# A change to a kernel

A Trainium2 kernel in raw Bass for eight cores. Each change is traced through the code before it is run; then its result is given, and at the end why.

## The inputs

From the reference program:

~~~python
kernel_name = 'mk_macaron_d1_jaxref_1024_b3c9ea'
~~~

The reference program's inputs, by name, type and shape, before any split over the cores:

~~~text
L0_attn_x: float32 [8, 2048, 1024]
L0_attn_w_qkv: float32 [3072, 1024]
L0_attn_b_qkv: float32 [3072]
L0_attn_w_out: float32 [1024, 1024]
L0_attn_b_out: float32 [1024]
L0_ffn_wqkv: float32 [2, 1024, 1536]
L0_ffn_q_scale: float32 [2, 64]
L0_ffn_k_scale: float32 [2, 64]
L0_ffn_wo: float32 [2, 512, 1024]
L0_ffn_ln_g: float32 [2, 1024]
L0_ffn_ln_b: float32 [2, 1024]
L0_ffn_w1: float32 [2, 1024, 5460]
L0_ffn_b1: float32 [2, 5460]
L0_ffn_w2: float32 [2, 2730, 1024]
L0_ffn_b2: float32 [2, 1024]
~~~

## The kernel

This version passes the check below. Parts that the changes do not touch are left out, as marked.

~~~python
import numpy as np
import ml_dtypes
from contextlib import ExitStack
import concourse.bass as bass
import concourse.mybir as mybir
from concourse.bass_utils import run_bass_kernel_spmd
F32 = mybir.dt.float32
BF16 = mybir.dt.bfloat16
AF = mybir.ActivationFunctionType
ALU = mybir.AluOpType
AX = mybir.AxisListType
BF = ml_dtypes.bfloat16
T = 2048
D = 1024
NT = 16
NF = 8
# ... lines 17 to 19 left out
HID = 2730
NH = 22
# ... lines 22 to 24 left out
ST_LN0 = 0
ST_RES = 5
ST_LIN = 6
ST_LN2 = 7
ST_FIN = 12
def st_attn(cl):
    return (1 if cl < 2 else 4) + 2 * cl
def st_mlp(cl):
    return st_attn(cl) + 1
def rot_tables():
# ... lines 35 to 41 left out
    scale = base[None, :] ** power[:, None]
# ... lines 43 to 61 left out
def mask_t_lin():
    k = np.arange(128)[:, None]
    q = np.arange(128)[None, :]
# ... lines 65 to 70 stand in the diff
    def __init__(self, nc, base, tag):
        self.nc, self.off, self.tag = nc, base, tag
    def put(self, name, shape, dtype):
        size = int(np.prod(shape[1:])) * np.dtype(mybir.dt.np(dtype)).itemsize
        t = self.nc.alloc_sbuf_tensor_at(f"{self.tag}_{name}", list(shape), dtype, offset=self.off)
        self.off += (size + 31) & ~31
        return t
SEMS = """const cpp cmask b1z
# ... lines 79 to 85 stand in the diff
    def __init__(self):
        self.es = ExitStack()
# ... lines 88 to 97 left out
    def din(self, name, shape, dtype):
        return self.nc.dram_tensor(name, list(shape), dtype, kind="ExternalInput").ap()
    def declare(self):
# ... lines 101 to 112 left out
        self.fw1 = self.din("fw1", [2, 1024, 5460], F32)
        self.fb1 = self.din("fb1", [2, 5460], F32)
        self.fw2 = self.din("fw2", [2, 2730, 1024], F32)
        self.fb2 = self.din("fb2", [2, 1024], F32)
        self.c_ident = self.din("c_ident", [128, 128], BF16)
        self.c_identf = self.din("c_identf", [128, 128], F32)
        self.c_maskf = self.din("c_maskf", [128, 640], BF16)
        self.c_maskl = self.din("c_maskl", [128, 128], BF16)
# ... lines 121 to 126 stand in the diff
        base = (nc.sbuf_base + 31) & ~31
        p = Region(nc, base, "c")
        self.X = p.put("X", [128, NT * D], F32)
        self.ident = p.put("ident", [128, 128], BF16)
        self.identf = p.put("identf", [128, 128], F32)
        self.maskf = p.put("maskf", [128, 640], BF16)
        self.maskl = p.put("maskl", [128, 128], BF16)
        self.onesb = p.put("onesb", [1, 128], BF16)
        self.lg_pp = p.put("lg", [128, 16], F32)
# ... lines 136 to 142 stand in the diff
        self.eps5, self.nhalf, self.tiny = (self.cc[:, i:i + 1] for i in range(3))
# ... lines 144 to 149 stand in the diff
        self.cs = a.put("cs", [128, NT * 64], BF16)
        self.cq = a.put("cq", [128, 4, NT * 64], BF16)
        self.qsb = a.put("qsb", [128, 4, 64], BF16)
        self.qsrow = a.put("qsrow", [1, 128], BF16)
        self.xs = a.put("xs", [128, 2, NF, 129], BF16)
        self.cast = a.put("cast", [128, 2, D], BF16)
# ... lines 156 to 163 left out
        self.c1 = a.put("c1", [128, 2, 512], F32)
        self.c2 = a.put("c2", [128, 2, 512], F32)
# ... lines 166 to 184 stand in the diff
        self.S = q.put("S", [128, 2, 520], F32)
        self.Sb = q.put("Sb", [128, 2, 520], BF16)
# ... lines 187 to 190 left out
        self.ln1 = q.put("ln1", [128, NF, QN * 128], BF16)
        self.lncast = q.put("lncast", [128, 2, D], BF16)
        self.wst = q.put("wst", [128, 1024], BF16)
        self.wt = q.put("wt", [128, NF, 512], BF16)
# ... lines 195 to 203 left out
        for r in (n, a, m, q):
            if r.off > nc.sbuf_top:
                raise MemoryError(f"{r.tag} ends at {r.off}")
        self.PT = es.enter_context(nc.psum_tensor("PT", [128, 1024], BF16))
        self.PS = es.enter_context(nc.psum_tensor("PS", [128, 3584], F32))
        bank = [self.PS[:, 512 * i:512 * (i + 1)] for i in range(7)]
# ... lines 210 to 224 stand in the diff
    def xt(self, t):
        return self.X[:, t * D:(t + 1) * D]
    def sp(self, e):
        s = self.sems
        e.dma_start(out=self.ident[:], in_=self.c_ident).then_inc(s["cmask"], 16)
# ... lines 230 to 236 stand in the diff
        for cl in range(4):
            if cl == 2:
# ... lines 239 to 242 left out
            self.wait_stage(e, st_attn(cl))
            for i in range(4):
# ... lines 245 to 256 stand in the diff
        for t in range(NT):
            if t >= 3:
                e.wait_ge(s["fin"], n * NT + t - 2)
            e.dma_start(out=self.xio[:, t % 3, :], in_=src[t * 128:(t + 1) * 128, :]).then_inc(s[f"xio{t % 3}"], 16)
# ... lines 261 to 263 left out
    def pool(self, e):
        nc, s = self.nc, self.sems
        e.wait_ge(s["b1z"], 2)
        with nc.allow_non_contiguous_dma("small"):
# ... lines 268 to 279 stand in the diff
            self.pool_attn(e, cl)
            self.pool_mlp(e, cl)
    def pool_attn(self, e, cl):
        s, l = self.sems, cl % 2
        self.wait_stage(e, st_attn(cl))
        for f in range(NF):
# ... lines 286 to 288 left out
        e.dma_start(out=self.qsrow[:, 0:64], in_=self.fqs[l].unsqueeze(0)).then_inc(s["qsr"], 16)
        e.dma_start(out=self.qsrow[:, 64:128], in_=self.fks[l].unsqueeze(0)).then_inc(s["qsr"], 16)
        for t in range(NT):
            g = cl * NT + t
            for qi in range(2):
# ... lines 294 to 297 left out
                c1v = self.c1[:, qi, :].rearrange("p (h u) -> p h u", u=64)
                tc = self.cq[:, 2 * qi, t * 64:(t + 1) * 64].unsqueeze(1).broadcast_to([128, 8, 64])
# ... lines 300 to 332 stand in the diff
        e.dma_start(out=self.abrow[:], in_=self.ab_qkv.unsqueeze(0)).then_inc(s["abr"], 16)
        e.dma_start(out=self.aorow[:], in_=self.ab_out.unsqueeze(0)).then_inc(s["aor"], 16)
        for qr in range(4):
# ... lines 336 to 340 left out
            for i in range(NF):
                w = qr * NF + i
# ... lines 343 to 345 left out
    def pe(self, e):
        s = self.sems
        e.wait_ge(s["cmask"], 64)
        e.wait_ge(s["const"], 1)
        for cl in range(4):
# ... lines 351 to 354 left out
    def pe_attn(self, e, cl):
        s = self.sems
        PT, ident = self.PT, self.ident
# ... lines 358 to 361 left out
        for t in range(NT):
# ... lines 363 to 372 left out
            else:
                e.wait_ge(s["res"], 2 * g)
            for gi, (reg, done) in enumerate(((self.pq, "q"), (self.pk, "k"), (self.pv, "v"))):
                for fc in range(NF):
                    off = 1 if fc < 4 else 0
# ... lines 378 to 407 left out
            for c in range(4):
                i = e.transpose(PT[:, c * 128:(c + 1) * 128], self.otm[:, ts, c * 128:(c + 1) * 128], ident[:])
# ... lines 410 to 413 left out
            for oh, reg in enumerate((self.pq, self.pk)):
                for c in range(4):
                    i = e.matmul(reg, self.ofm[:, ts, c * 128:(c + 1) * 128], self.wo[:, c, oh * 512:(oh + 1) * 512],
# ... lines 417 to 473 stand in the diff
        e.wait_ge(s["abr"], 16)
        e.wait_ge(s["aor"], 16)
        for qr in range(4):
            for tt in range(QN):
                n = qr * QN + tt
                e.wait_ge(s["lnout"], NT + n + 1)
                if tt:
                    e.wait_ge(s["ln1"], n)
                for fc in range(NF):
                    i = e.transpose(PT[:, fc * 128:(fc + 1) * 128], self.lncast[:, tt % 2, fc * 128:(fc + 1) * 128], ident[:])
# ... lines 484 to 515 left out
            for tt in range(QN):
                tg, ts = qr * QN + tt, tt % 2
                if tt == 0:
                    e.wait_ge(s["l_wo"], (qr + 1) * NF)
# ... lines 520 to 550 left out
                for oh in range(2):
                    for fc in range(NF):
                        e.matmul(self.ds[oh], self.lofm[:, fc * 128:(fc + 1) * 128], self.woT[:, fc, oh * 512:(oh + 1) * 512],
                                 start=(fc == 0), stop=False)
                    e.matmul(self.ds[oh], self.onesb[:], self.aorow[0:1, oh * 512:(oh + 1) * 512],
                             start=False, stop=True).then_inc(s["l_out"], 1)
    def dve(self, e):
        s = self.sems
        self.nch = 0
        e.memset(self.b1a_pp[:], 0.0).then_inc(s["b1z"], 1)
        e.memset(self.b1g_pp[:], 0.0).then_inc(s["b1z"], 1)
        e.memset(self.eps5, 1e-5)
        e.memset(self.nhalf, -0.5)
# ... lines 564 to 573 stand in the diff
                self.dve_lin(e)
                for t in range(NT):
# ... lines 576 to 580 left out
    def chain(self, e, ins):
        self.nch += 1
        ins.then_inc(self.sems["vch"], 1)
        e.wait_ge(self.sems["vch"], self.nch)
# ... lines 585 to 587 left out
    def dve_ln(self, e, n, src, dst):
        s = self.sems
        sc, qc, nm, rs = self.ln_cols(n)
        e.wait_ge(s["lnsq"], n + 1)
        e.reduce_sum(qc, self.scr[:], axis=AX.X).then_inc(s["lnred"], 1)
        self.chain(e, e.reduce_sum(sc, src, axis=AX.X))
        self.chain(e, e.tensor_scalar(nm, sc, -1.0 / D, None, ALU.mult))
        self.chain(e, e.tensor_mul(rs, nm, nm))
        e.scalar_tensor_tensor(qc, qc, 1.0 / D, rs, ALU.mult, ALU.subtract).then_inc(s["lnvar"], 1)
        e.wait_ge(s["lnrs"], n + 1)
        i = e.tensor_scalar(dst, src, nm, rs, ALU.add, ALU.mult)
        i.then_inc(s["lnout"], 1)
        return i
    def dve_res(self, e, n):
        s = self.sems
# ... lines 603 to 606 left out
    def dve_attn(self, e, cl):
        s = self.sems
        PT = self.PT
# ... lines 610 to 618 left out
        for i4 in range(4):
            e.wait_ge(s["cst"], 16 * (cl * 4 + i4 + 1))
# ... lines 621 to 623 left out
            e.tensor_tensor(ov, tv, qv, ALU.mult).then_inc(s["mkt"], 1)
# ... lines 625 to 627 left out
        for t in range(NT):
# ... lines 629 to 647 left out
            for qi, reg in enumerate((self.pq, self.pk)):
                if g:
                    e.wait_ge(s["c1"], 2 * g - 1 + qi)
                e.tensor_tensor(self.qn[:, qi, :].rearrange("p (h u) -> p h u", u=64),
                                reg.rearrange("p (h u) -> p h u", u=64),
                                rss[:, qi * 8:qi * 8 + 8].unsqueeze(2).broadcast_to([128, 8, 64]), ALU.mult).then_inc(s["qn"], 1)
            for qi in range(2):
# ... lines 655 to 660 left out
                e.tensor_tensor(c2v[:, :, 32:64], qnv[:, :, 0:32], ts1, ALU.mult).then_inc(s["c2"], 1)
            for qi, (dst, tr, done) in enumerate(((self.qf[:, ts, :], "qT", "qf"), (self.kf[:, t % 6, :], "kT", "kf"))):
# ... lines 663 to 666 left out
                e.tensor_copy(dst, PT[:, qi * 512:(qi + 1) * 512]).then_inc(s[done], 1)
            for h in range(FH):
# ... lines 669 to 671 left out
                e.reduce_max(self.stat[:, acol:acol + 1], self.sreg[h % 2][:, 0:m * 128], axis=AX.X, negate=True).then_inc(s["mx"], 1)
                e.wait_ge(s["pT"], hh + 1)
                e.tensor_tensor(self.at[:, h % 2, 0:m * 128], PT[:, 0:m * 128], self.maskf[:, (5 - m) * 128:640],
                                ALU.mult).then_inc(s["at"], 1)
# ... lines 676 to 678 left out
            e.tensor_copy(self.ofm[:, ts, :], PT[:, 0:512]).then_inc(s["ofm"], 1)
            for oh, reg in enumerate((self.pq, self.pk)):
                e.wait_ge(s["wo_mm"], 2 * g + oh + 1)
                xo = self.X[:, t * D + oh * 512:t * D + (oh + 1) * 512]
# ... lines 683 to 752 stand in the diff
        e.memset(self.S[:, 1, :], 0.0)
        e.memset(self.Sb[:, 1, :], 0.0).then_inc(s["l_Sb"], 1)
        for i4 in range(QN):
            e.memset(self.v1l[:, i4, :].rearrange("p (h u) -> p h u", u=65)[:, :, 64:65], 1.0)
        for qr in range(4):
            for tt in range(QN):
# ... lines 759 to 761 left out
                e.tensor_copy(self.ln1[:, :, tt * 128:(tt + 1) * 128],
                              PT[:].rearrange("p (cc u) -> p cc u", u=128)).then_inc(s["ln1"], 1)
            for og in range(6):
                for i4 in range(4):
# ... lines 766 to 769 left out
                    e.tensor_copy(self.wt[:, :, i4 * 128:(i4 + 1) * 128],
                                  PT[:].rearrange("p (cc u) -> p cc u", u=128)).then_inc(s["lw"], 1)
                for tt in range(QN):
# ... lines 773 to 775 left out
                    if og < 4:
# ... lines 777 to 779 left out
                        dst = self.qtm if og < 2 else self.ktm
                        e.scalar_tensor_tensor(dst[:, tt, (og % 2) * 512:(og % 2) * 512 + 512], ps, 0.0, self.eexp[:],
                                               ALU.max, ALU.add).then_inc(s["l_qk"], 1)
# ... lines 783 to 786 left out
            for i8 in range(NF):
                e.wait_ge(s["l_woT"], qr * NF + i8 + 1)
                e.tensor_copy(self.woT[:, :, i8 * 128:(i8 + 1) * 128],
                              PT[:].rearrange("p (cc u) -> p cc u", u=128)).then_inc(s["l_wo"], 1)
            for tt in range(QN):
                tg, ts = qr * QN + tt, tt % 2
                e.wait_ge(s["lqT"], tg + 1)
                e.tensor_copy(self.lqf[:, ts, :], PT[:]).then_inc(s["lqf"], 1)
                e.wait_ge(s["lkT"], tg + 1)
                e.tensor_copy(self.lkf[:, ts, :], PT[:]).then_inc(s["lkf"], 1)
                So, Sn = (tg + 1) % 2, tg % 2
                for h in range(LH):
                    hh, nq = tg * LH + h, h % 2
                    e.wait_ge(s["l_at"], hh + 1)
                    e.tensor_tensor(self.lat[:, h % 3, :], self.atr[h % 3], self.maskl[:], ALU.mult).then_inc(s["l_atm"], 1)
                    e.wait_ge(s["l_av"], hh + 1)
                    e.tensor_scalar(self.nrc[:, nq * 2:nq * 2 + 1], self.lav[nq][:, 64:65], 1e-6, None, ALU.add).then_inc(s["l_nr"], 1)
# ... lines 804 to 806 left out
                for hf in range(2):
                    e.tensor_tensor(self.S[:, Sn, hf * 260:hf * 260 + 260], self.ds[hf][:, 0:260],
                                    self.S[:, So, hf * 260:hf * 260 + 260], ALU.add).then_inc(s["l_S"], 1)
# ... lines 810 to 814 left out
                e.tensor_copy(self.lofm[:], PT[:]).then_inc(s["l_ofm"], 1)
                for oh in range(2):
                    e.wait_ge(s["l_out"], 2 * tg + oh + 1)
                    xo = self.X[:, tg * D + oh * 512:tg * D + (oh + 1) * 512]
                    i = e.tensor_tensor(xo, self.ds[oh], xo, ALU.add)
                    i.then_inc(s["l_res"], 1)
    def act(self, e):
        s = self.sems
# ... lines 823 to 825 left out
        for cl in range(4):
# ... lines 827 to 832 left out
    def act_ln(self, e, n, src, ready):
        s = self.sems
        sc, qc, nm, rs = self.ln_cols(n)
# ... lines 836 to 838 left out
        e.activation(self.scr[:], src, AF.Square).then_inc(s["lnsq"], 1)
        e.wait_ge(s["lnvar"], n + 1)
        e.activation(sc, qc, AF.Ln, bias=self.eps5).then_inc(s["lnln"], 1)
        e.wait_ge(s["lnln"], n + 1)
        e.activation(rs, sc, AF.Exp, scale=self.nhalf).then_inc(s["lnrs"], 1)
    def act_attn(self, e, cl):
        s = self.sems
        self.wait_stage(e, st_attn(cl))
        for t in range(NT):
# ... lines 848 to 855 left out
            e.activation(rss[:, 16:32], rss[:, 0:16], AF.Ln, bias=self.tiny).then_inc(s["rln"], 1)
            e.wait_ge(s["rln"], g + 1)
            e.activation(rss[:, 0:16], rss[:, 16:32], AF.Exp, scale=self.nhalf).then_inc(s["rn"], 1)
            for h in range(FH):
# ... lines 860 to 862 left out
                e.activation(self.ex[:, h % 2, 0:m * 128], self.sreg[h % 2][:, 0:m * 128], AF.Exp,
                             bias=self.stat[:, acol:acol + 1]).then_inc(s["ex"], 1)
                e.wait_ge(s["rc"], hh + 1)
                e.activation(self.otm[:, ts, h * 64:(h + 1) * 64], self.avr[h % 2][:, 0:64], AF.Copy,
# ... lines 867 to 897 stand in the diff
        for qr in range(4):
            for tt in range(QN):
                self.act_ln(e, NT + qr * QN + tt, self.xt(qr * QN + tt), self.stage_end(ST_LIN))
            for k in range(qr * 16, qr * 16 + 16):
                e.wait_ge(s["l_emin"], k + 1)
                e.activation(self.eexp[:], self.emin[:], AF.Exp).then_inc(s["l_eexp"], 1)
            for tg in range(qr * QN, qr * QN + QN):
                for h in range(LH):
                    hh, nq = tg * LH + h, h % 2
                    e.wait_ge(s["l_rc"], hh + 1)
                    e.activation(self.lotm[:, h * 64:(h + 1) * 64], self.lav[nq][:, 0:64], AF.Copy,
                                 scale=self.nrc[:, nq * 2 + 1:nq * 2 + 2]).then_inc(s["l_otm"], 1)
# ... lines 910 to 914 left out
def kernel(L0_attn_x, L0_attn_w_qkv, L0_attn_b_qkv, L0_attn_w_out, L0_attn_b_out,
# ... lines 916 to 946 left out
    res = run_bass_kernel_spmd(mk.nc, in_maps, core_ids=list(range(8)))
    return np.stack([res.results[c]["y"] for c in range(8)], axis=0)
~~~

## The check

Each version is built for the chip and then run in the instruction-level simulator with its race detector on. The run must end, and the outputs must be finite and agree with the reference within bounds. A version can fail by a data race, a semaphore race, a deadlock, NaN or inf, wrong values, a read of memory that it has not written, or a refusal by the build. The simulator fills memory that was never written with NaN and refuses most reads of bytes that still belong to an earlier tile. The race detector takes semaphore waits and drains, with what follows from them, as order. Queue order serves between TensorE's matmuls and transposes, except in the row-tile case below; on another engine it does not order a compute instruction's write after an earlier compute instruction's read, whatever the distance. It also counts as data races, when nothing orders them, two engines on one PSUM bank and 32-partition quadrant, reads included; two matmuls from different row tiles of one tiling mode into one bank and quadrant; and two Pool instructions in which different Q7 cores both read or both write the same 16 partitions, the cores being counted from each operand's start partition. A wait on an engine's compute instruction covers its earlier compute instructions. Most reads of SBUF or PSUM bytes last written under another tensor's name are refused, padding included.

## Change 1, to the kernel above

~~~diff
--- before.py
+++ after.py
@@ -65,6 +65,12 @@
     return (k <= q).astype(np.float32).astype(BF)
 def wj_of(j):
     return min(128, HID - 128 * j)
+W1B = 4
+UNITS = [(j, 0) for j in range(3)] + [(j, 1) for j in range(3)] + [(j, th) for j in range(3, NH) for th in range(2)]
+NU = len(UNITS)
+LN_TILE = {1: (2, 0), 2: (2, 2), 4: (3, 0), 5: (3, 2)}
+def unit_end(nw):
+    return nw // NH * NU + UNITS.index((nw % NH, 1)) + 1
 def ktiles(t):
     return list(range(max(0, t - 4), t + 1))
 class Region:
@@ -79,7 +85,7 @@
 xio0 xio1 xio2 lnsq lnred lnvar lnln lnrs lnout spill yout
 wqkv wo qsr cst qsp qscp mkt cast xs_T xs q k v sq ssq rln rn qn c1 c2 qpb qT qf kT kf
 sc mx ex pT at av rc otm oT ofm wo_mm res
-m_sq m_sum sh m_cm m_ln m_rs m_mr mrsh nrm nT ln2 w1_0 w1_1 pa pg abf gelu h2 w2 w2mm w2t tb m_res bnd
+m_st m_sh0 m_sh1 m_sh2 m_sh3 m_var m_ln m_rs nrmA nrmB nT ln2d ln2a bnd w1_0 w1_1 w1_2 w1_3 w2 mm1 gelu h2 mm2 m_res b2in b2hi b2lo b2out
 abr aor l_sz lT ln1 lw_T lw l_p l_emin l_eexp l_qk wst l_woT l_wo l_wst2 lqT lqf lkT lkf l_at l_atm l_av l_nr l_rc l_otm l_ds l_S l_Sb l_oT l_ofm l_out l_res
 vch x1in fin""".split()
 class MK:
@@ -121,6 +127,7 @@
         self.c_tabs = [self.din(n, [128, NT * 64], BF16) for n in ("c_csq", "c_sxq", "c_csk", "c_sxk")]
         self.y = nc.dram_tensor("y", [T, D], F32, kind="ExternalOutput").ap()
         self.x2_spill = nc.dram_tensor("x2spill", [T, D], F32, kind="Internal").ap()
+        self.b2hl = nc.dram_tensor("b2hl", [2, 2, D], BF16, kind="Internal").ap()
         self.sems = {n: self.es.enter_context(nc.semaphore("s_" + n)) for n in SEMS}
     def place(self):
         nc, es = self.nc, self.es
@@ -136,7 +143,6 @@
         self.lb_pp = p.put("lb", [128, 16], F32)
         self.b1a_pp = p.put("b1a", [128, 2 * NH], F32)
         self.b1g_pp = p.put("b1g", [128, 2 * NH], F32)
-        self.b2_pp = p.put("b2", [128, 16], F32)
         self.stat = p.put("stat", [128, 128], F32)
         self.scr = p.put("scr", [128, 1024], F32)
         self.cc = p.put("cc", [128, 4], F32)
@@ -144,6 +150,8 @@
         work = p.off
         n = Region(nc, work, "n")
         self.xio = n.put("xio", [128, 3, D], F32)
+        self.b2f = n.put("b2f", [2, D], F32)
+        self.b2h = n.put("b2h", [2, 2, D], BF16)
         a = Region(nc, work, "a")
         self.wqkv = a.put("wqkv", [128, NF, 1536], BF16)
         self.wo = a.put("wo", [128, 4, 1024], BF16)
@@ -166,19 +174,18 @@
         self.rn = a.put("rn", [128, 4, 32], F32)
         self.qpb = a.put("qpb", [128, 2, 512], BF16)
         m = Region(nc, work, "m")
-        self.st2 = m.put("st2", [128, 64], F32)
-        self.sh2 = m.put("sh2", [128, 32], F32)
-        self.cm = m.put("cm", [128, 32], F32)
-        self.mr = m.put("mr", [128, 64], F32)
-        self.nrm = m.put("nrm", [128, 2, D], BF16)
+        self.Q = m.put("Q", [128, 4, NT, 2], F32)
+        self.bst = m.put("bst", [128, 2, 12], F32)
+        self.mu = m.put("mu", [128, 4, 8], F32)
+        self.rs = m.put("rs", [128, 4, 8], F32)
+        self.dif = m.put("dif", [128, 4, 8], F32)
+        self.nrm = m.put("nrm", [128, 4, D], BF16)
         self.ln2 = m.put("ln2", [128, NF, 1025], BF16)
         self.bnd = m.put("bnd", [128, NF, 1], BF16)
         self.h2 = m.put("h2", [128, NH, 1024], BF16)
-        self.w1b = m.put("w1b", [128, 2, NF, 256], BF16)
-        self.abf = m.put("abf", [128, 2, 512], BF16)
-        self.gbf = m.put("gbf", [128, 2, 512], BF16)
-        self.wof = m.put("wof", [128, NH, 128], BF16)
-        self.w2t = m.put("w2t", [128, 1024], F32)
+        self.w2b = m.put("w2b", [128, NH, 1024], BF16)
+        self.w1b = m.put("w1b", [128, W1B, NF, 256], BF16)
+        self.gbf = m.put("gbf", [128, 3, 512], BF16)
         q = Region(nc, work, "l")
         self.abrow = q.put("abrow", [1, 3072], BF16)
         self.aorow = q.put("aorow", [1, 1024], BF16)
@@ -210,15 +217,16 @@
         self.sreg = [self.PS[:, 0:640], self.PS[:, 1024:1664]]
         self.pq, self.pk, self.pv = bank[4], bank[5], bank[6]
         self.avr = [self.pv[:, 0:65], self.pq[:, 0:65]]
-        self.pa, self.pg = bank[0:2], bank[2:4]
+        self.pa, self.pg = bank[0:3], bank[3:6]
+        self.pt2 = [self.PT, bank[6].bitcast(BF16)]
         self.lp = bank[0:3]
         self.ds = bank[0:2]
         self.atr = [b[:, 0:128] for b in bank[2:5]]
         self.lav = [b[:, 0:65] for b in bank[5:7]]
     def stage_end(self, k):
-        return {ST_LN0 + 1: ("lnout", NT), 2: ("res", 32), 3: ("m_res", 128), 4: ("res", 64), ST_RES: ("m_res", 256),
+        return {ST_LN0 + 1: ("lnout", NT), 2: ("res", 32), 3: ("m_res", 32), 4: ("res", 64), ST_RES: ("m_res", 64),
                 ST_LIN: ("fin", NT), ST_LN2: ("l_res", 2 * NT), ST_LN2 + 1: ("lnout", 3 * NT), 9: ("res", 96),
-                10: ("m_res", 384), 11: ("res", 128), ST_FIN: ("m_res", 512)}[k]
+                10: ("m_res", 96), 11: ("res", 128), ST_FIN: ("m_res", 128)}[k]
     def wait_stage(self, e, k):
         name, count = self.stage_end(k)
         e.wait_ge(self.sems[name], count)
@@ -230,7 +238,13 @@
         e.dma_start(out=self.identf[:], in_=self.c_identf).then_inc(s["cmask"], 16)
         e.dma_start(out=self.maskf[:], in_=self.c_maskf).then_inc(s["cmask"], 16)
         e.dma_start(out=self.maskl[:], in_=self.c_maskl).then_inc(s["cmask"], 16)
+        e.dma_start(out=self.b2f[:], in_=self.fb2).then_inc(s["b2in"], 16)
         for t in range(NT):
+            if t == 4:
+                e.wait_ge(s["b2hi"], 1)
+                e.wait_ge(s["b2lo"], 1)
+                for k in range(2):
+                    e.dma_start(out=self.b2hl[:, k, :], in_=self.b2h[:, k, :]).then_inc(s["b2out"], 16)
             if t >= 3:
                 e.wait_ge(s["lnout"], t - 2)
             e.dma_start(out=self.xio[:, t % 3, :], in_=self.x_in[t * 128:(t + 1) * 128, :]).then_inc(s[f"xio{t % 3}"], 16)
@@ -245,12 +259,24 @@
                 if cl * 4 + i:
                     e.wait_ge(s["mkt"], cl * 4 + i)
                 e.dma_start(out=self.cs[:], in_=self.c_tabs[i]).then_inc(s["cst"], 16)
+            self.sp_mlp(e, cl)
         e.wait_ge(s["spill"], 16 * NT)
         self.sp_reload(e, 1, self.x2_spill)
         for t in range(NT):
             e.wait_ge(s["fin"], NT + t + 1)
             e.dma_start(out=self.y[t * 128:(t + 1) * 128, :], in_=self.xt(t)).then_inc(s["yout"], 16)
         e.wait_ge(s["yout"], 16 * NT)
+    def sp_mlp(self, e, cl):
+        s, Q = self.sems, self.Q
+        for b in range(4):
+            t0, t1 = 4 * b, 4 * b + 4
+            e.wait_ge(s["m_st"], cl * (NT + 1) + 1 + min(t1 + 1, NT))
+            e.dma_start(out=Q[0:127, 1, t0:t1, :], in_=Q[1:128, 0, t0:t1, :]).then_inc(s[f"m_sh{b}"], 16)
+            up = min(t1, NT - 1)
+            e.dma_start(out=Q[127:128, 1, t0:up, :], in_=Q[0:1, 0, t0 + 1:up + 1, :]).then_inc(s[f"m_sh{b}"], 16)
+            e.dma_start(out=Q[1:128, 2, t0:t1, :], in_=Q[0:127, 3, t0:t1, :]).then_inc(s[f"m_sh{b}"], 16)
+            dn = max(t0, 1)
+            e.dma_start(out=Q[0:1, 2, dn:t1, :], in_=Q[127:128, 3, dn - 1:t1 - 1, :]).then_inc(s[f"m_sh{b}"], 16)
     def sp_reload(self, e, n, src):
         s = self.sems
         self.wait_stage(e, ST_FIN if n else ST_RES)
@@ -268,12 +294,12 @@
             for l in range(2):
                 for dst, src in ((self.lg_pp[:, l * 8:(l + 1) * 8], self.flng[l].rearrange("(c p) -> p c", p=128)),
                                  (self.lb_pp[:, l * 8:(l + 1) * 8], self.flnb[l].rearrange("(c p) -> p c", p=128)),
-                                 (self.b2_pp[:, l * 8:(l + 1) * 8], self.fb2[l].rearrange("(c p) -> p c", p=128)),
                                  (self.b1a_pp[:, l * NH:l * NH + 21], self.fb1[l, 0:2688].rearrange("(c p) -> p c", p=128)),
                                  (self.b1a_pp[0:42, l * NH + 21:l * NH + 22], self.fb1[l, 2688:2730].unsqueeze(1)),
                                  (self.b1g_pp[:, l * NH:l * NH + 21], self.fb1[l, 2730:5418].rearrange("(c p) -> p c", p=128)),
-                                 (self.b1g_pp[0:42, l * NH + 21:l * NH + 22], self.fb1[l, 5418:5460].unsqueeze(1))):
+                                 (self.b1g_pp[64:106, l * NH + 21:l * NH + 22], self.fb1[l, 5418:5460].unsqueeze(1))):
                     e.dma_start(out=dst, in_=src, allow_slow_non_contiguous=True).then_inc(s["cpp"], 16)
+        e.wait_ge(s["b2out"], 32)
         for cl in range(4):
             if cl == 2:
                 self.pool_lin(e)
@@ -300,33 +326,43 @@
                 e.tensor_tensor(c1v, qnv, tc, ALU.mult).then_inc(s["c1"], 1)
     def pool_mlp(self, e, cl):
         s, l = self.sems, cl % 2
-        for c in range(4):
-            if c == 0:
-                e.wait_ge(s["m_sum"], NT * (cl + 1))
-            src = (self.st2[0:127, 32:48], self.st2[0:127, 48:64], self.st2[127:128, 32:47], self.st2[127:128, 48:63])[c]
-            dst = (self.sh2[1:128, 0:16], self.sh2[1:128, 16:32], self.sh2[0:1, 1:16], self.sh2[0:1, 17:32])[c]
-            e.dma_start(out=dst, in_=src).then_inc(s["sh"], 16)
-        e.wait_ge(s["m_rs"], cl + 1)
-        e.dma_start(out=self.mr[0:127, 32:64], in_=self.mr[1:128, 0:32]).then_inc(s["mrsh"], 16)
-        e.dma_start(out=self.mr[127:128, 32:47], in_=self.mr[0:1, 1:16]).then_inc(s["mrsh"], 16)
-        e.dma_start(out=self.mr[127:128, 48:63], in_=self.mr[0:1, 17:32]).then_inc(s["mrsh"], 16)
-        for g in range(2):
-            cg = cl * 2 + g
-            for j in range(NH):
-                wj, n = wj_of(j), cg * NH + j
-                if j >= 2:
-                    e.wait_ge(s["pg"], 2 * (n - 1))
-                e.dma_start(out=self.w1b[:, j % 2, :, 0:wj],
-                            in_=self.fw1[l, :, 128 * j:128 * j + wj].rearrange("(a p) h -> p a h", p=128)).then_inc(s[f"w1_{j % 2}"], 16)
-                e.dma_start(out=self.w1b[:, j % 2, :, 128:128 + wj],
-                            in_=self.fw1[l, :, HID + 128 * j:HID + 128 * j + wj].rearrange("(a p) h -> p a h", p=128)).then_inc(s[f"w1_{j % 2}"], 16)
-            for of in range(8):
-                n = cg * 8 + of
-                if n:
-                    e.wait_ge(s["w2mm"], 2 * n)
-                e.dma_start(out=self.wof[:, 0:21, :],
-                            in_=self.fw2[l, 0:2688, of * 128:(of + 1) * 128].rearrange("(j p) o -> p j o", p=128)).then_inc(s["w2"], 16)
-                e.dma_start(out=self.wof[0:42, 21, :], in_=self.fw2[l, 2688:HID, of * 128:(of + 1) * 128]).then_inc(s["w2"], 16)
+        self.wait_stage(e, st_mlp(cl))
+        nw = self.pool_w1(e, cl, 0, W1B)
+        for b in range(2):
+            self.pool_nrm(e, cl, b)
+        for j in range(NH):
+            nw = self.pool_w1(e, cl, nw, W1B + j + 1)
+            wj = wj_of(j)
+            e.dma_start(out=self.w2b[0:wj, j, :], in_=self.fw2[l, 128 * j:128 * j + wj, :]).then_inc(s["w2"], 16)
+        e.dma_start(out=self.w2b[42:44, NH - 1, :], in_=self.b2hl[l]).then_inc(s["w2"], 16)
+        nw = self.pool_w1(e, cl, nw, NH + W1B)
+        self.pool_nrm(e, cl, 2)
+        self.pool_nrm(e, cl, 3)
+        self.pool_w1(e, cl, nw, 2 * NH)
+    def pool_w1(self, e, cl, nw, upto):
+        s, l = self.sems, cl % 2
+        w1v = self.fw1[l].rearrange("(a p) (two h) -> p a two h", p=128, two=2)
+        while nw < upto:
+            j, slot = nw % NH, nw % W1B
+            wj = wj_of(j)
+            if nw >= W1B:
+                e.wait_ge(s["mm1"], cl * 2 * NU + unit_end(nw - W1B))
+            dst = self.w1b[:, slot, :, 0:256 if wj == 128 else 128].rearrange("p a (two h) -> p a two h", two=2)
+            for k in range(2):
+                e.dma_start(out=dst[:, :, k, 0:wj], in_=w1v[:, :, k, 128 * j:128 * j + wj]).then_inc(s[f"w1_{slot}"], 16)
+            nw += 1
+        return nw
+    def pool_nrm(self, e, cl, b):
+        s = self.sems
+        n = cl * 4 + b
+        e.wait_ge(s["m_rs"], n + 1)
+        if b:
+            e.wait_ge(s["nT"], 4 * n)
+        for i4 in range(4):
+            t = 4 * b + i4
+            i = e.tensor_scalar(self.nrm[:, i4, 512:1024], self.X[:, t * D + 512:(t + 1) * D],
+                                self.mu[:, b, 4 + i4:5 + i4], self.rs[:, b, 4 + i4:5 + i4], ALU.subtract, ALU.mult)
+        i.then_inc(s["nrmB"], 1)
     def pool_lin(self, e):
         s = self.sems
         self.wait_stage(e, ST_LIN)
@@ -417,57 +453,81 @@
                                  start=(c == 0), stop=(c == 3))
                 i.then_inc(s["wo_mm"], 1)
     def pe_mlp(self, e, cl):
-        s, PT, ident = self.sems, self.PT, self.ident
+        s = self.sems
+        for k in range(4):
+            self.pe_lnpair(e, cl, 0, k)
         for g in range(2):
             cg = cl * 2 + g
+            for u, (j, th) in enumerate(UNITS):
+                if g == 0 and u == 3:
+                    self.pe_lnpair(e, cl, 1, 3)
+                wj, r = wj_of(j), g * (NU + 8) + u
+                nw = g * NH + j
+                e.wait_ge(s[f"w1_{nw % W1B}"], 32 * self.w1_loads(cl, nw))
+                if u >= 3:
+                    e.wait_ge(s["h2"], cg * NU + u - 2)
+                elif g:
+                    e.wait_ge(s["m_res"], 2 * (cg * 8 - 2 + u))
+                if g == 0 and th == 0:
+                    self.wait_ln2(e, cl, 0)
+                elif th and u <= 3:
+                    self.wait_ln2(e, cl, 2 * g + 1)
+                elif g:
+                    self.wait_ln2(e, cl, 2)
+                w = self.w1b[:, nw % W1B, :, :]
+                if wj == 128:
+                    self.pe_w1(e, self.pa[r % 3], w[:, :, 0:128], th)
+                    self.pe_w1(e, self.pg[r % 3], w[:, :, 128:256], th).then_inc(s["mm1"], 1)
+                else:
+                    self.pe_w1(e, self.pa[r % 3][0:64 + wj, :], w[:, :, 0:64 + wj], th).then_inc(s["mm1"], 1)
+                if g == 0 and u < 3:
+                    self.pe_lnpair(e, cl, 1, u)
             for tt in range(8):
-                n = cg * 8 + tt
-                e.wait_ge(s["nrm"], n + 1)
-                if tt or g:
-                    e.wait_ge(s["ln2"], n)
-                for fc in range(NF):
-                    i = e.transpose(PT[:, fc * 128:(fc + 1) * 128], self.nrm[:, tt % 2, fc * 128:(fc + 1) * 128], ident[:])
-                i.then_inc(s["nT"], 1)
-            e.wait_ge(s["ln2"], (cg + 1) * 8)
-            for j in range(NH):
-                wj, n = wj_of(j), cg * NH + j
-                e.wait_ge(s[f"w1_{j % 2}"], 32 * (cg * 11 + j // 2 + 1))
-                for th in range(2):
-                    if j:
-                        e.wait_ge(s["abf"], 2 * n - 1 + th)
-                    elif g:
-                        e.wait_ge(s["m_res"], 64 * cg)
-                    for fc in range(NF):
-                        off = (1 if fc < 4 else 0) + th * 512
-                        i = e.matmul(self.pa[th][0:wj, :], self.w1b[:, j % 2, fc, 0:wj], self.ln2[:, fc, off:off + 512],
-                                     start=(fc == 0), stop=(fc == NF - 1))
-                    i.then_inc(s["pa"], 1)
-                    if j:
-                        e.wait_ge(s["gelu"], 2 * n - 1 + th)
-                    for fc in range(NF):
-                        off = (1 if fc < 4 else 0) + th * 512
-                        i = e.matmul(self.pg[th][0:wj, :], self.w1b[:, j % 2, fc, 128:128 + wj], self.ln2[:, fc, off:off + 512],
-                                     start=(fc == 0), stop=(fc == NF - 1))
-                    i.then_inc(s["pg"], 1)
-            e.wait_ge(s["h2"], 2 * NH * (cg + 1))
-            for of in range(8):
-                n = cg * 8 + of
-                e.wait_ge(s["w2"], 32 * (n + 1))
-                for th in range(2):
-                    if of:
-                        e.wait_ge(s["w2t"], 2 * n - 1 + th)
-                    for j in range(NH):
-                        wj = wj_of(j)
-                        i = e.matmul(self.pa[th], self.wof[0:wj, j, :], self.h2[0:wj, j, th * 512:(th + 1) * 512],
+                r = g * (NU + 8) + NU + tt
+                if tt < 3:
+                    e.wait_ge(s["h2"], cg * NU + NU - 2 + tt)
+                else:
+                    e.wait_ge(s["m_res"], 2 * (cg * 8 + tt - 2))
+                if tt == 0:
+                    e.wait_ge(s["w2"], 16 * (NH + 1) * (cl + 1))
+                for j in range(NH):
+                    kj = 128 if j < NH - 1 else wj_of(j) + 2
+                    if tt == 0 and j == NH - 1:
+                        e.wait_ge(s["h2"], (cg + 1) * NU)
+                    for oh, reg in enumerate((self.pa[r % 3], self.pg[r % 3])):
+                        i = e.matmul(reg, self.h2[0:kj, j, tt * 128:(tt + 1) * 128], self.w2b[0:kj, j, oh * 512:(oh + 1) * 512],
                                      start=(j == 0), stop=(j == NH - 1))
-                    i.then_inc(s["w2mm"], 1)
-                for tt in range(8):
-                    k = n * 8 + tt
-                    if tt % 4 == 0:
-                        e.wait_ge(s["w2t"], 2 * n + tt // 4 + 1)
-                    if of or tt >= 2:
-                        e.wait_ge(s["m_res"], k - 1)
-                    e.transpose(self.pg[tt % 2][:, 0:128], self.w2t[:, tt * 128:(tt + 1) * 128], self.identf[:]).then_inc(s["tb"], 1)
+                i.then_inc(s["mm2"], 1)
+                if g == 0 and tt in LN_TILE:
+                    b, k = LN_TILE[tt]
+                    self.pe_lnpair(e, cl, b, k)
+                    self.pe_lnpair(e, cl, b, k + 1)
+    def pe_w1(self, e, reg, w, th):
+        for fc in range(NF):
+            off = (1 if fc < 4 else 0) + th * 512
+            i = e.matmul(reg, w[:, fc, :], self.ln2[:, fc, off:off + 512], start=(fc == 0), stop=(fc == NF - 1))
+        return i
+    def w1_loads(self, cl, nw):
+        return cl * len(range(nw % W1B, 2 * NH, W1B)) + nw // W1B + 1
+    def wait_ln2(self, e, cl, b):
+        s = self.sems
+        n = 2 * (cl * 4 + b + 1)
+        e.wait_ge(s["ln2d"], n)
+        e.wait_ge(s["ln2a"], n)
+    def pe_lnpair(self, e, cl, b, k):
+        s = self.sems
+        n = cl * 4 + b
+        if k == 0:
+            e.wait_ge(s["nrmA"], n + 1)
+            e.wait_ge(s["nrmB"], n + 1)
+        if 4 * n + k >= 2:
+            e.wait_ge(s[("ln2d", "ln2a")[k % 2]], 2 * n + k // 2)
+        for f2 in range(2):
+            for i4 in range(4):
+                fc = 2 * k + f2
+                i = e.transpose(self.pt2[k % 2][:, (f2 * 4 + i4) * 128:(f2 * 4 + i4 + 1) * 128],
+                                self.nrm[:, i4, fc * 128:(fc + 1) * 128], self.ident[:])
+        i.then_inc(s["nT"], 1)
     def pe_lin(self, e):
         s, PT, ident = self.sems, self.PT, self.ident
         self.wait_stage(e, ST_LIN)
@@ -564,10 +624,14 @@
         e.memset(self.tiny, 1e-24)
         e.memset(self.onesb[:], 1.0).then_inc(s["const"], 1)
         e.wait_ge(s["cmask"], 64)
+        e.wait_ge(s["b2in"], 16)
+        e.tensor_copy(self.b2h[:, 0, :], self.b2f[:]).then_inc(s["b2hi"], 1)
+        e.wait_ge(s["b2hi"], 1)
+        e.tensor_tensor(self.b2h[:, 1, :], self.b2f[:], self.b2h[:, 0, :], ALU.subtract).then_inc(s["b2lo"], 1)
         for t in range(NT):
             e.wait_ge(s[f"xio{t % 3}"], self.xio_count(0, t))
             i = self.dve_ln(e, t, self.xio[:, t % 3, :], self.xt(t))
-        e.wait_ge(s["cpp"], 16 * 14)
+        e.wait_ge(s["cpp"], 16 * 12)
         for cl in range(4):
             if cl == 2:
                 self.dve_res(e, 0)
@@ -683,70 +747,98 @@
                 i = e.tensor_tensor(xo, reg, xo, ALU.add)
                 i.then_inc(s["res"], 1)
     def dve_mlp(self, e, cl):
-        s, l, PT = self.sems, cl % 2, self.PT
-        st2, sh2, cm, mr = self.st2, self.sh2, self.cm, self.mr
+        s, l = self.sems, cl % 2
         self.wait_stage(e, st_mlp(cl))
-        e.memset(mr[:], 0.0)
-        e.memset(sh2[0:1, :], 0.0)
-        for t in range(NT):
-            e.reduce_sum(st2[:, t:t + 1], self.X[:, t * D:t * D + 512], axis=AX.X)
-            e.wait_ge(s["m_sq"], 2 * (cl * NT + t + 1))
-            e.reduce_sum(st2[:, 32 + t:33 + t], self.X[:, t * D + 512:(t + 1) * D], axis=AX.X).then_inc(s["m_sum"], 1)
-        e.wait_ge(s["sh"], 64 * (cl + 1))
-        e.wait_ge(s["m_sum"], NT * (cl + 1))
-        self.chain(e, e.tensor_add(cm[:], st2[:, 0:32], sh2[:]))
-        self.chain(e, e.tensor_scalar(mr[:, 0:16], cm[:, 0:16], -1.0 / D, None, ALU.mult))
-        self.chain(e, e.tensor_mul(mr[:, 16:32], mr[:, 0:16], mr[:, 0:16]))
-        e.scalar_tensor_tensor(mr[:, 32:48], cm[:, 16:32], 1.0 / D, mr[:, 16:32], ALU.mult, ALU.subtract).then_inc(s["m_cm"], 1)
-        e.wait_ge(s["mrsh"], 48 * (cl + 1))
+        e.memset(self.h2[32:64, NH - 1, :], 1.0)
+        e.memset(self.ln2[:, :, 0:1], 0.0)
+        e.memset(self.Q[:], 0.0).then_inc(s["m_st"], 1)
+        e.wait_ge(s["m_st"], cl * (NT + 1) + 1)
+        for t in range(5):
+            self.dve_stat(e, cl, t)
+        self.dve_block(e, cl, 0)
+        self.dve_nrm(e, cl, 0)
+        for k in (0, 2):
+            self.dve_lnpair(e, cl, 0, k)
+        for t in range(5, 9):
+            self.dve_stat(e, cl, t)
+        self.dve_block(e, cl, 1)
+        self.dve_nrm(e, cl, 1)
         for g in range(2):
             cg = cl * 2 + g
+            for u, (j, th) in enumerate(UNITS):
+                if g == 0 and u in (1, 3):
+                    self.dve_lnpair(e, cl, 1, u - 1)
+                if g == 0 and u == 6:
+                    self.wait_ln2(e, cl, 1)
+                    e.tensor_copy(self.bnd[:], self.ln2[:, :, 1024:1025]).then_inc(s["bnd"], 1)
+                if g == 0 and 8 <= u < 15:
+                    self.dve_stat(e, cl, u + 1)
+                if g == 0 and u in (20, 22):
+                    self.dve_block(e, cl, u // 2 - 8)
+                wj, r, n = wj_of(j), g * (NU + 8) + u, cg * NU + u
+                e.wait_ge(s["gelu"], n + 1)
+                e.scalar_tensor_tensor(self.h2[0:wj, j, th * 512:(th + 1) * 512], self.pa[r % 3][0:wj, :],
+                                       self.b1a_pp[0:wj, l * NH + j:l * NH + j + 1], self.gbf[0:wj, u % 3, :],
+                                       ALU.add, ALU.mult).then_inc(s["h2"], 1)
             if g == 0:
-                e.memset(self.ln2[:, :, 0:1], 0.0)
-            else:
                 e.wait_ge(s["bnd"], cl + 1)
-                e.wait_ge(s["pg"], 2 * NH * cg)
+                e.wait_ge(s["mm1"], (cg + 1) * NU)
                 e.tensor_copy(self.ln2[:, :, 0:1], self.bnd[:])
             for tt in range(8):
-                t, n = 8 * g + tt, cg * 8 + tt
-                if n >= 2:
-                    e.wait_ge(s["nT"], n - 1)
-                e.tensor_scalar(self.nrm[:, tt % 2, 0:512], self.X[:, t * D:t * D + 512],
-                                mr[:, t:t + 1], mr[:, 16 + t:17 + t], ALU.add, ALU.mult)
-                e.tensor_scalar(self.nrm[:, tt % 2, 512:1024], self.X[:, t * D + 512:(t + 1) * D],
-                                mr[:, 32 + t:33 + t], mr[:, 48 + t:49 + t], ALU.add, ALU.mult).then_inc(s["nrm"], 1)
-                e.wait_ge(s["nT"], n + 1)
-                for fc in range(NF):
-                    lc = l * 8 + fc
-                    i = e.tensor_scalar(self.ln2[:, fc, 1 + tt * 128:1 + (tt + 1) * 128], PT[:, fc * 128:(fc + 1) * 128],
-                                        self.lg_pp[:, lc:lc + 1], self.lb_pp[:, lc:lc + 1], ALU.mult, ALU.add)
-                i.then_inc(s["ln2"], 1)
-            if g == 0:
-                e.wait_ge(s["ln2"], (cg + 1) * 8)
-                e.tensor_copy(self.bnd[:], self.ln2[:, :, 1024:1025]).then_inc(s["bnd"], 1)
-            for j in range(NH):
-                for th in range(2):
-                    n = (cg * NH + j) * 2 + th
-                    e.wait_ge(s["pa"], n + 1)
-                    e.tensor_scalar(self.abf[:, th, :], self.pa[th], self.b1a_pp[:, l * NH + j:l * NH + j + 1], None,
-                                    ALU.add).then_inc(s["abf"], 1)
-                    e.wait_ge(s["gelu"], n + 1)
-                    e.wait_ge(s["abf"], n + 1)
-                    e.tensor_mul(self.h2[:, j, th * 512:(th + 1) * 512], self.abf[:, th, :], self.gbf[:, th, :]).then_inc(s["h2"], 1)
-            for of in range(8):
-                n = cg * 8 + of
-                for th in range(2):
-                    e.wait_ge(s["w2mm"], 2 * n + th + 1)
-                    if n:
-                        e.wait_ge(s["tb"], 8 * n)
-                    e.tensor_scalar(self.w2t[:, th * 512:(th + 1) * 512], self.pa[th],
-                                    self.b2_pp[:, l * 8 + of:l * 8 + of + 1], None, ALU.add).then_inc(s["w2t"], 1)
-                for tt in range(8):
-                    t = 8 * g + tt
-                    e.wait_ge(s["tb"], n * 8 + tt + 1)
-                    xo = self.X[:, t * D + of * 128:t * D + (of + 1) * 128]
-                    i = e.tensor_tensor(xo, self.pg[tt % 2][:, 0:128], xo, ALU.add)
-                    i.then_inc(s["m_res"], 1)
+                t, r = 8 * g + tt, g * (NU + 8) + NU + tt
+                e.wait_ge(s["mm2"], cg * 8 + tt + 1)
+                for oh, reg in enumerate((self.pa[r % 3], self.pg[r % 3])):
+                    xo = self.X[:, t * D + oh * 512:t * D + (oh + 1) * 512]
+                    e.tensor_tensor(xo, reg, xo, ALU.add).then_inc(s["m_res"], 1)
+                if g == 0 and tt == 0:
+                    self.dve_nrm(e, cl, 2)
+                if g == 0 and tt in LN_TILE:
+                    self.dve_lnpair(e, cl, *LN_TILE[tt])
+                if g == 0 and tt == 2:
+                    self.dve_nrm(e, cl, 3)
+    def dve_stat(self, e, cl, t):
+        s = self.sems
+        st = self.bst[:, t % 2, :]
+        if t >= 2:
+            e.wait_ge(s["m_st"], cl * (NT + 1) + t)
+        e.bn_stats(st[:, 0:6], self.X[:, t * D:t * D + 512])
+        self.chain(e, e.bn_stats(st[:, 6:12], self.X[:, t * D + 512:(t + 1) * D]))
+        e.bn_aggr(self.Q[:, 0, t, :], st[:, 0:6])
+        e.bn_aggr(self.Q[:, 3, t, :], st[:, 6:12]).then_inc(s["m_st"], 1)
+    def dve_block(self, e, cl, b):
+        s = self.sems
+        t0 = 4 * b
+        e.wait_ge(s[f"m_sh{b}"], 64 * (cl + 1))
+        e.wait_ge(s["m_st"], cl * (NT + 1) + 1 + min(t0 + 5, NT))
+        A, B = self.Q[:, 0:2, t0:t0 + 4, :], self.Q[:, 2:4, t0:t0 + 4, :]
+        two = lambda a: a.rearrange("p (v i) -> p v i", i=4)
+        mu, rs, d = two(self.mu[:, b, :]), two(self.rs[:, b, :]), two(self.dif[:, b, :])
+        e.tensor_tensor(mu, A[:, :, :, 0], B[:, :, :, 0], ALU.add)
+        e.tensor_tensor(d, A[:, :, :, 0], B[:, :, :, 0], ALU.subtract)
+        self.chain(e, e.tensor_tensor(rs, A[:, :, :, 1], B[:, :, :, 1], ALU.add))
+        e.tensor_scalar(mu, mu, 0.5, None, ALU.mult)
+        self.chain(e, e.tensor_tensor(d, d, d, ALU.mult))
+        self.chain(e, e.tensor_scalar(d, d, 0.25, None, ALU.mult))
+        e.scalar_tensor_tensor(rs, rs, 0.5, d, ALU.mult, ALU.add).then_inc(s["m_var"], 1)
+    def dve_nrm(self, e, cl, b):
+        s = self.sems
+        n = cl * 4 + b
+        e.wait_ge(s["m_rs"], n + 1)
+        if b:
+            e.wait_ge(s["nT"], 4 * n)
+        for i4 in range(4):
+            t = 4 * b + i4
+            i = e.tensor_scalar(self.nrm[:, i4, 0:512], self.X[:, t * D:t * D + 512],
+                                self.mu[:, b, i4:i4 + 1], self.rs[:, b, i4:i4 + 1], ALU.subtract, ALU.mult)
+        i.then_inc(s["nrmA"], 1)
+    def dve_lnpair(self, e, cl, b, k):
+        s, l = self.sems, cl % 2
+        e.wait_ge(s["nT"], (cl * 4 + b) * 4 + k + 1)
+        for f2 in range(2):
+            fc = 2 * k + f2
+            i = e.tensor_scalar(self.ln2[:, fc, 1 + b % 2 * 512:513 + b % 2 * 512], self.pt2[k % 2][:, f2 * 512:(f2 + 1) * 512],
+                                self.lg_pp[:, l * 8 + fc:l * 8 + fc + 1], self.lb_pp[:, l * 8 + fc:l * 8 + fc + 1], ALU.mult, ALU.add)
+        i.then_inc(s["ln2d"], 1)
     def dve_lin(self, e):
         s, PT = self.sems, self.PT
         self.wait_stage(e, ST_LIN)
@@ -867,31 +959,45 @@
                              scale=self.stat[:, acol + 1:acol + 2]).then_inc(s["otm"], 1)
     def act_mlp(self, e, cl):
         s, l = self.sems, cl % 2
-        st2, mr = self.st2, self.mr
         self.wait_stage(e, st_mlp(cl))
-        for t in range(NT):
-            n = 2 * (cl * NT + t)
-            if n:
-                e.wait_ge(s["m_sq"], n - 1)
-            e.activation(self.scr[:, 0:512], self.X[:, t * D:t * D + 512], AF.Square,
-                         accum_out=st2[:, 16 + t:17 + t]).then_inc(s["m_sq"], 1)
-            if n:
-                e.wait_ge(s["m_sq"], n)
-            e.activation(self.scr[:, 512:1024], self.X[:, t * D + 512:(t + 1) * D], AF.Square,
-                         accum_out=st2[:, 48 + t:49 + t]).then_inc(s["m_sq"], 1)
-        e.wait_ge(s["m_cm"], cl + 1)
-        e.activation(mr[:, 48:64], mr[:, 32:48], AF.Ln, bias=self.eps5).then_inc(s["m_ln"], 1)
-        e.wait_ge(s["m_ln"], cl + 1)
-        e.activation(mr[:, 16:32], mr[:, 48:64], AF.Exp, scale=self.nhalf).then_inc(s["m_rs"], 1)
-        for cg in (2 * cl, 2 * cl + 1):
-            for j in range(NH):
-                for th in range(2):
-                    n = (cg * NH + j) * 2 + th
-                    e.wait_ge(s["pg"], n + 1)
-                    if n >= 2:
-                        e.wait_ge(s["h2"], n - 1)
-                    e.activation(self.gbf[:, th, :], self.pg[th], AF.Gelu,
-                                 bias=self.b1g_pp[:, l * NH + j:l * NH + j + 1]).then_inc(s["gelu"], 1)
+        self.act_rs(e, cl, 0)
+        for k in (1, 3):
+            self.act_lnpair(e, cl, 0, k)
+        self.act_rs(e, cl, 1)
+        for g in range(2):
+            cg = cl * 2 + g
+            for u, (j, th) in enumerate(UNITS):
+                if g == 0 and u in (2, 3):
+                    self.act_lnpair(e, cl, 1, 2 * u - 3)
+                wj, r, n = wj_of(j), g * (NU + 8) + u, cg * NU + u
+                e.wait_ge(s["mm1"], n + 1)
+                if n >= 3:
+                    e.wait_ge(s["h2"], n - 2)
+                if wj == 128:
+                    src, bias = self.pg[r % 3], self.b1g_pp[:, l * NH + j:l * NH + j + 1]
+                else:
+                    src, bias = self.pa[r % 3][64:64 + wj, :], self.b1g_pp[64:64 + wj, l * NH + j:l * NH + j + 1]
+                e.activation(self.gbf[0:wj, u % 3, :], src, AF.Gelu, bias=bias).then_inc(s["gelu"], 1)
+            if g == 0:
+                self.act_rs(e, cl, 2)
+                self.act_rs(e, cl, 3)
+                for b, k in LN_TILE.values():
+                    self.act_lnpair(e, cl, b, k + 1)
+    def act_rs(self, e, cl, b):
+        s = self.sems
+        n = cl * 4 + b + 1
+        e.wait_ge(s["m_var"], n)
+        e.activation(self.dif[:, b, :], self.rs[:, b, :], AF.Ln, bias=self.eps5).then_inc(s["m_ln"], 1)
+        e.wait_ge(s["m_ln"], n)
+        e.activation(self.rs[:, b, :], self.dif[:, b, :], AF.Exp, scale=self.nhalf).then_inc(s["m_rs"], 1)
+    def act_lnpair(self, e, cl, b, k):
+        s, l = self.sems, cl % 2
+        e.wait_ge(s["nT"], (cl * 4 + b) * 4 + k + 1)
+        for f2 in range(2):
+            fc = 2 * k + f2
+            i = e.activation(self.ln2[:, fc, 1 + b % 2 * 512:513 + b % 2 * 512], self.pt2[k % 2][:, f2 * 512:(f2 + 1) * 512],
+                             AF.Identity, bias=self.lb_pp[:, l * 8 + fc:l * 8 + fc + 1], scale=self.lg_pp[:, l * 8 + fc:l * 8 + fc + 1])
+        i.then_inc(s["ln2a"], 1)
     def act_lin(self, e):
         s = self.sems
         self.wait_stage(e, ST_LIN)
~~~

### Trace

1. The diff, in order.
- Constants: `UNITS` (3+3+38 = 44, so `NU` = 44), `W1B` = 4, `LN_TILE`, `unit_end`. New semaphores.
- DRAM `b2hl`; SBUF `b2_pp` dropped; `b2f`, `b2h` in region n; region m redone (`Q`, `bst`, `mu`, `rs`, `dif`, `nrm`, `h2`, `w2b`, `w1b`, `gbf`).
- PSUM: `pa` banks 0-2, `pg` banks 3-5, `pt2` = `PT` and bank 6; `m_res` stage counts 32 per layer.
- SP: bias store, `sp_mlp` shifts. Pool: tail gate bias at partition 64, weight loads, half of `nrm`. PE: `pe_mlp`. DVE: bias split, statistics, evacuation. ACT: `act_rs`, `act_lnpair`, gelu.

2. Space. Persistent: 65536+256+512+1280+256+256+64+64+192+192+512+4096+32 = 73248. Region m: 512+96+128·3+8192+16416+32+45056+45056+16384+3072 = 135200. Sum 208448; 208 KiB is 212992, leaving 4544 for whatever lies below `sbuf_base`. The exact base and top are not printed, but the Trainium skill's usable size leaves room.

3. Bias path. DVE waits `b2in` 16, writes the high part, waits `b2hi`, writes the low part. SP waits both at t = 4, then two stores raise `b2out` to 32. Pool waits 32 before any attention load, so `wqkv`, which covers those bytes of region n, is ordered if Pool loads it (its lines are left out). DVE at that point needs only `cmask` and `b2in`, both issued earlier, so no cycle. `cpp`: 6 loads × 2 = 12, matching `16 * 12`.

4. Does the tail tile read unwritten weights? j = 21 writes columns 0:42 and 64:106 of its slot, while PE takes `w[:, :, 0:64 + wj]`, including 42:64. Slot 1 (nw = 21) was filled by nw = 17 and slot 3 (nw = 43) by nw = 39, same layer and name. Finite; those output rows 42-63 are never read. Gelu reads `pa[64:106]` with bias at 64:106, where the moved bias load lands.

5. K = 44 in the second product. `h2[32:64, 21]` is set to 1.0; units then overwrite 0:42, leaving rows 42 and 43 at one. `w2b[42:44, 21]` gets `b2hl[l]`, high and low. `w2` counts 23 loads, `16 * (NH + 1)`. Consistent.

6. Statistics. `m_st` per layer: 1 memset + 16. `dve_stat` t waits cl·17+t, so stat t−2 is complete before its `bst` slot is reused. SP block 0 waits 1+5, covering t = 4, which `Q[0:1, 0, 1:5]` needs; block 3 waits 1+16, with `up` = 15. Four transfers give 64 per `m_sh`, waited in full. DVE has issued t ≤ 4, t ≤ 8, and at u = 20, 22 all of 9..15, so no starvation. Algebra: plane 0 + plane 2 is own first half with previous second half; plane 1 + plane 3 is next first half with own second half, as the removed `sh2` and `mr` had it. Equal halves give var = mean of variances + (d/2)², as coded. In `dve_block`, the `chain` on `rs` covers `mu` and `d`, and each later read has a chain.

7. `nrm` and transposes. nT order on PE: block 0 k 0-3; then (1,0),(1,1),(1,2) after u = 0,1,2, and (1,3) before u = 3; then tiles 1,2,4,5. Rewriting `nrm` for block b ≥ 1 waits nT ≥ 4n on both DVE and Pool. A pair waits `ln2d` or `ln2a` ≥ 2n + k//2, exactly the earlier pairs of its bank.

8. Is there a cycle at u = 3? PE needs ACT's (1,1) before (1,3): ACT does it after gelu 0 and 1, both available. PE (1,2) needs DVE (1,0), placed before DVE u = 1. `wait_ln2(cl, 1)` at u = 3 needs DVE (1,2) and ACT (1,3), each after unit 2 or earlier. It advances. At tiles: DVE nrm 2 follows tile 0, PE pair (2,0) follows mm2 of tile 1; nrm 3 follows DVE (2,2), which waits only for the PE pair after mm2 of tile 2. Pool's nw = 25 waits mm1 for all 44 units, which need no `w2`, then Pool supplies blocks 2 and 3. No deadlock.

9. PSUM rotation. r = g·52 + u or + 44 + tt. u ≥ 3 waits for unit u−3. Tile 0: r = 44, slot 2, last held by u = 41; the wait is 42, so it is covered; tiles 1, 2 wait 43, 44. g = 1, u = 0: r = 52, slot 1, last tile 5 (r = 49); wait 2(8cg−2) covers tile 5; u = 1, 2 cover tiles 6, 7. In the tail, DVE reads `pa[0:42]` only after the gelu, so the two readers do not meet in that bank.

10. Does `gbf` break across groups? Slot is u % 3 and 44 % 3 = 2, so u = 0 of g = 1 reuses slot 0 of unit 42, while ACT's wait h2 ≥ 44−2 (layer 0) covers only units to 41. The suspicion closes elsewhere: ACT also waits mm1 for that unit, and PE earlier waited `h2` ≥ (cg+1)·NU at tile 0. Across layers the stage wait does it.

11. `ln2`, `h2`, `w1b` overwrites. Block 1 writes columns 513..1024 while th = 0 reads 0..512: disjoint. `bnd` is taken at u = 6 after both counters, before block 3. Column 0 is replaced after mm1 = (cg+1)·NU, and PE reads it after a later `ln2d`. `h2` of g = 1 is written after gelu, after mm1, after the earlier mm2 on PE, which completes matmuls in program order per the Trainium skill's TensorE page. Weight slots wait `unit_end(nw - W1B)`, e.g. nw = 4 waits mm1 ≥ 4, unit 3 being j = 0, th = 1. Loads per slot and layer are 11, as `w1_loads` counts.

12. Legality. Casting loads issue from Pool; Pool touches only SBUF in `pool_nrm`; partition starts of the compute operands are 0, 32, 64; transposes write bf16. `bank[6].bitcast(BF16)` is the least documented form. Each `m_res` is two per tile, 32 per layer, matching the stages.

13. Forecast: no fault was found. The riskiest access is ACT's reuse of `gbf` at the group edge, closed by `e.wait_ge(s["h2"], (cg + 1) * NU)` on PE. The narrow SBUF margin and the bitcast leave some doubt; a pass is expected.

Verdict before the run: it passes the check (chance of passing: 82 in 100).

### Result

The version passed the check. It also gave the right result on a Trainium2 chip.

## Why change 1 passed

A near version failed with a semaphore race:

~~~text
SemaphoreRace: DVE (I-29119) waits for semaphore $153 s_m_sh >= 192, which can be met by SP (I-172) (incremented it to 144), SP (I-173) (incremented it to 160), SP (I-174) (incremented it to 176), SP (I-175) (incremented it to 192) and also by SP (I-177) (incremented it to 208), SP (I-178) (incremented it to 224), SP (I-179) (incremented it to 240), SP (I-180) (incremented it to 256): on hardware the wait may pass after either.
~~~

From that version to this one:

~~~diff
--- before.py
+++ after.py
@@ -86,5 +86,5 @@
 wqkv wo qsr cst qsp qscp mkt cast xs_T xs q k v sq ssq rln rn qn c1 c2 qpb qT qf kT kf
 sc mx ex pT at av rc otm oT ofm wo_mm res
-m_st m_sh m_var m_ln m_rs nrmA nrmB nT ln2d ln2a bnd w1_0 w1_1 w1_2 w1_3 w2 mm1 gelu h2 mm2 m_res b2in b2hi b2lo b2out
+m_st m_sh0 m_sh1 m_sh2 m_sh3 m_var m_ln m_rs nrmA nrmB nT ln2d ln2a bnd w1_0 w1_1 w1_2 w1_3 w2 mm1 gelu h2 mm2 m_res b2in b2hi b2lo b2out
 abr aor l_sz lT ln1 lw_T lw l_p l_emin l_eexp l_qk wst l_woT l_wo l_wst2 lqT lqf lkT lkf l_at l_atm l_av l_nr l_rc l_otm l_ds l_S l_Sb l_oT l_ofm l_out l_res
 vch x1in fin""".split()
@@ -272,10 +272,10 @@
             t0, t1 = 4 * b, 4 * b + 4
             e.wait_ge(s["m_st"], cl * (NT + 1) + 1 + min(t1 + 1, NT))
-            e.dma_start(out=Q[0:127, 1, t0:t1, :], in_=Q[1:128, 0, t0:t1, :]).then_inc(s["m_sh"], 16)
+            e.dma_start(out=Q[0:127, 1, t0:t1, :], in_=Q[1:128, 0, t0:t1, :]).then_inc(s[f"m_sh{b}"], 16)
             up = min(t1, NT - 1)
-            e.dma_start(out=Q[127:128, 1, t0:up, :], in_=Q[0:1, 0, t0 + 1:up + 1, :]).then_inc(s["m_sh"], 16)
-            e.dma_start(out=Q[1:128, 2, t0:t1, :], in_=Q[0:127, 3, t0:t1, :]).then_inc(s["m_sh"], 16)
+            e.dma_start(out=Q[127:128, 1, t0:up, :], in_=Q[0:1, 0, t0 + 1:up + 1, :]).then_inc(s[f"m_sh{b}"], 16)
+            e.dma_start(out=Q[1:128, 2, t0:t1, :], in_=Q[0:127, 3, t0:t1, :]).then_inc(s[f"m_sh{b}"], 16)
             dn = max(t0, 1)
-            e.dma_start(out=Q[0:1, 2, dn:t1, :], in_=Q[127:128, 3, dn - 1:t1 - 1, :]).then_inc(s["m_sh"], 16)
+            e.dma_start(out=Q[0:1, 2, dn:t1, :], in_=Q[127:128, 3, dn - 1:t1 - 1, :]).then_inc(s[f"m_sh{b}"], 16)
     def sp_reload(self, e, n, src):
         s = self.sems
@@ -809,5 +809,5 @@
         s = self.sems
         t0 = 4 * b
-        e.wait_ge(s["m_sh"], 64 * (cl * 4 + b + 1))
+        e.wait_ge(s[f"m_sh{b}"], 64 * (cl + 1))
         e.wait_ge(s["m_st"], cl * (NT + 1) + 1 + min(t0 + 5, NT))
         A, B = self.Q[:, 0:2, t0:t0 + 4, :], self.Q[:, 2:4, t0:t0 + 4, :]
~~~

The place easiest to break is the shift count. In layer `cl` = 0, `sp_mlp` issues block 2's four transfers at `m_st` ≥ 14 and block 3's at `m_st` ≥ 17. DVE issues the last statistic (t = 15) at u = 14, but `dve_block` for block 2 only at u = 20. Both groups can therefore be in flight when DVE waits for block 2.

The near version counted both on `m_sh`. Its wait for block 2 was 64·3 = 192, which block 2's increments (144 to 192, I-172 to I-175) or block 3's (208 to 256, I-177 to I-180) can help fill, as the message says. Block 2's shifted statistics might then still be missing; no chip run of that version is shown.

The rule is in the message, and the Trainium skill's DMA page gives it too: two in-flight DMAs sharing a semaphore can satisfy a wait for part of their total early; the page's remedy is one semaphore per in-flight slot.

Here `.then_inc(s[f"m_sh{b}"], 16)` and `e.wait_ge(s[f"m_sh{b}"], 64 * (cl + 1))` leave only block b's four transfers to reach the total. The next layer's increments follow SP's wait on a higher `m_st`, which DVE raises only after this wait. Blocks 0 and 1 were ordered already: the next block's last statistic follows their `dve_block`.

The trace in hindsight. The forecast was right. Step 6 decided the synchronisation, with "Four transfers give 64 per `m_sh`, waited in full", but it did not ask whether blocks 2 and 3 fly together or what keeps the next layer's increments out; step 13 named `gbf` as the riskiest access instead. Step 3 rested on left-out `wqkv` lines, and step 2 on an unprinted base. The build's acceptance settles the 4544-byte margin and the `bitcast` of bank 6.

To carry over. When a change lets transfers for several blocks run ahead of the engine that waits per block, check whether a later block's DMAs can be issued before the earlier block's wait, and whether they raise the same semaphore.
